# A change to a kernel

A Trainium2 kernel in raw Bass. Each change is traced through the code before it is run; then its result is given, and at the end why.

## The inputs

The reference program's inputs, by name, type and shape:

~~~text
x: float32 [32, 256, 256]
adj: float32 [256, 256]
L0_gnn_weight: float32 [256, 256]
L0_gnn_bias: float32 [256]
L0_ffn_weight: float32 [256, 256]
L1_gnn_Wq: float32 [256, 256]
L1_gnn_Wk: float32 [256, 256]
L1_gnn_Wv: float32 [256, 256]
L1_ffn_W: float32 [7, 160, 160]
L1_ffn_b: float32 [7, 160]
~~~

## The kernel

This version passes the check below. Parts that the changes do not touch are left out, as marked.

~~~python
from contextlib import ExitStack
import concourse.bass as bass
from concourse import mybir
from concourse.alu_op_type import AluOpType as ALU
ACT = mybir.ActivationFunctionType
AX = mybir.AxisListType
F32 = mybir.dt.float32
BF16 = mybir.dt.bfloat16
I32 = mybir.dt.int32
F32R = mybir.dt.float32r
PARTS = ("high", "low")
PRODUCTS = ((0, 0), (0, 1), (1, 0))
P = 128
# ... lines 14 to 24 left out
MARK_COL, MUL_COL, OPCODE_COL = 0, 1, 29
NIBBLES_COL, NIBBLES = 64, 4
OUTPUT_COL, OUTPUT_W = 128, 32
NIB = 16
GE_A, GE_B, GE_OP, GE_RESULT = 0, 1, 30, 2
N_POS_USED = 2
# ... lines 31 to 40 left out
def adj_ffn_kernel(nc, x, adj, adj_turned, gnn_w, gnn_b, ffn_w, wq, wk, wv_turned, mlp, layers, ge, out):
    B, N, D = x.shape
    LAYERS, GE = layers, ge
    NT = N // P
    DT = D // P
    TILES = B * NT
    UB = 2
    UT = UB * NT
    UNITS = B // UB
    UW = UT * D
# ... lines 51 to 54 left out
    SLOTS = CW * CHUNKS // N_POS_USED // P
    GROUP = 16
    GROUPS = TILES // GROUP
# ... lines 58 to 63 stand in the diff
    RELUS = LAYERS - 1
    NF = NIBBLES + 1
    x_rows = x.rearrange("b (h p) d -> p (b h) d", p=P)
# ... lines 67 to 70 left out
    with ExitStack() as ctx:
        def sb(name, shape, dt=F32):
            return ctx.enter_context(nc.sbuf_tensor(name, shape, dt))
        def sem(name):
            return ctx.enter_context(nc.semaphore(name))
        AHEAD = 3
        x_all = sb("x_all", [P, TILES, D])
        xn_all = sb("xn_all", [P, TILES, D])
# ... lines 79 to 81 left out
        ones = sb("ones", [P, P])
# ... lines 83 to 99 left out
        iota_slot = iota_p[:, 0:TILES]
        before = sb("before", [P, P])
        places = sb("places", [P, NIBBLES])
        iota_down = sb("iota_down", [P, NIBBLES * NIB])
        iota_up = sb("iota_up", [P, NIB])
        buf_w = sb("buf_w", [P, UW])
        buf_m = sb("buf_m", [P, UW])
# ... lines 107 to 132 left out
        total_i = sb("total_i", [1, 1], I32)
        found = sb("found", [P, N_POS_USED, SLOTS])
        packed = sb("packed", [P, SLOTS])
        psum = ctx.enter_context(nc.psum_tensor("psum", [P, 8, 512], F32))
        bias_bc = q_rows[:, 0:2, :].rearrange("p t d -> p (t d)").bitcast(F32)
        diagonal = q_rows[:, 2:UT, :].rearrange("p t d -> p (t d)").bitcast(F32).rearrange("p (a i) -> p a i", a=2)
        def tiles(buf):
            return buf[:].rearrange("p (t d) -> p t d", d=D)
        xn_a = [tiles(buf_n), tiles(buf_w)]
        y_t = [b[:].rearrange("p (b e n) -> p b e n", b=UB, e=DT) for b in (buf_m, buf_t)]
# ... lines 143 to 146 left out
        rel_sq = buf_w[:].rearrange("p (b m n) -> p b m n", b=UB, m=NT)
        hit = adj_t[:, 0, :].rearrange("p (t i) -> p t i", t=UT)
        code = adj_t[:, 1, :].rearrange("p (t g) -> p t g", g=NIBBLES)
# ... lines 150 to 165 stand in the diff
        taken = [0]
        def take(n):
            taken[0] += n
            return room[:, taken[0] - n:taken[0]]
        f_rows = take(HALF * P).rearrange("p (s f) -> p s f", f=P)
        f_t = take(CW)
        hid = [[take(CW) for _ in range(CHUNKS)] for _ in range(2)]
        hid_r = [take(CW) for _ in range(2)]
        last_sb = take(CW)
# ... lines 175 to 177 left out
        to_part = take(GROUP * P).rearrange("p (s q) -> p s q", s=GROUP)
        parcels = take(GROUP * (SENT + 1) * TILES).rearrange("p (s f t) -> p s f t", s=GROUP, f=SENT + 1)
        arrived = take((SENT + 1) * TILES).rearrange("p (f t) -> p f t", f=SENT + 1)
        slot_free, slot_row_f = take(SLOTS), take(SLOTS)
        slot_tile, slot_row = take(SLOTS).bitcast(I32), take(SLOTS).bitcast(I32)
        slot_marks = take(SLOTS * OUTPUT_W).rearrange("p (s c) -> p s c", s=SLOTS)
        slot_cols = take(SLOTS * OUTPUT_W).rearrange("p (s c) -> p s c", s=SLOTS)
        nibbles_i = take((NIBBLES + 1) * TILES).bitcast(I32).rearrange("p (f t) -> p f t", t=TILES)
        rows_f = take(NF * ROOM).rearrange("p (f t) -> p f t", f=NF)
        results = take(ROOM // 2).bitcast(BF16)
        to_part_t = take(GROUP * P // 2).bitcast(BF16).rearrange("p (s q) -> p s q", s=GROUP)
# ... lines 189 to 194 stand in the diff
            return rows[:, :, bass.ds(SLOTS * j, SLOTS)] if not isinstance(j, int) else rows[:, :, SLOTS * j:SLOTS * (j + 1)]
        def half(buf, k, b):
            t = UT * k + NT * b
# ... lines 198 to 202 left out
        def after(k, first=0):
            return k >= first if isinstance(k, int) else True
# ... lines 205 to 215 left out
        ln_rows = [sem(f"ln{i}_rows") for i in range(4)]
# ... lines 217 to 226 left out
        summed_ready, q_ready = sem("summed_ready"), sem("q_ready")
# ... lines 228 to 236 left out
        hits_ready, codes_ready, base_ready = sem("hits_ready"), sem("codes_ready"), sem("base_ready")
        base_stored, output_stored, ids_ready = sem("base_stored"), sem("output_stored"), sem("ids_ready")
        source_parcels, rows_known, cols_gathered, marks_ready, cols_scattered = (
            sem("source_parcels"), sem("rows_known"), sem("cols_gathered"), sem("marks_ready"), sem("cols_scattered"))
# ... lines 241 to 247 stand in the diff
        f_ready, all_results, back_onehots = sem("f_ready"), sem("all_results"), sem("back_onehots")
        sent_back, back_step, digit_step = sem("sent_back"), sem("back_step"), sem("digit_step")
        f_turned, f_t_ready = sem("f_turned"), sem("f_t_ready")
        main_done = [sem(f"main{c}_done") for c in range(CHUNKS)]
        hid_ready = [sem(f"hid{c}_ready") for c in range(CHUNKS)]
        rem_done, hid_r_ready = sem("rem_done"), sem("hid_r_ready")
        hid_high = [sem(f"hid{c}_high") for c in range(CHUNKS)]
# ... lines 255 to 261 stand in the diff
        def stand_alone(engine, name):
            if name not in waited:
                waited[name] = sem(f"waited_{name}")
            engine.sem_inc(waited[name], 1)
        Y, G = (1, 2), (3, 4)
# ... lines 267 to 273 stand in the diff
        def _(sp):
            for par in range(2):
                sp.dma_start(unit(x_all, par), unit(x_rows, par)).then_inc(x_loaded[par], 16)
# ... lines 277 to 286 left out
            def store(k):
                sp.wait_ge(base_ready, k + 1)
# ... lines 289 to 298 left out
        def _(pool):
            pool.memset(eps[:], EPS)
            pool.memset(ones[:], 1.0).then_inc(consts_ready, 1)
            pool.memset(ident[:], 0.0).then_inc(zeros_ready, 1)
            pool.memset(before[:], 1.0).then_inc(zeros_ready, 1)
# ... lines 304 to 318 left out
            def add_bias(k):
                pool.wait_ge(ln_rows[0], k + 1)
                pool.tensor_tensor(unit(x_all, k), unit(x_all, k),
                                   bias_bc.unsqueeze(1).to_broadcast([P, UT, D]), ALU.add).then_inc(bias_added, 1)
# ... lines 323 to 340 left out
            def rounded(k):
# ... lines 342 to 347 left out
                ins.then_inc(q_ready, 1)
            def add_rows(k):
                pool.wait_ge(ln_rows[3], k + 1)
                for b in range(UB):
                    ins = pool.tensor_tensor(half(x_all, k, b), half(x_all, k, b), half(xn_all, k, b), ALU.add)
                ins.then_inc(base_ready, 1)
            def pair_squares(k):
                for b in range(UB):
                    pool.wait_ge(sq_ready, UB * k + b + 1)
                    pool.tensor_tensor(rel_sq[:, b, 0], rel_sq[:, b, 0], rel_sq[:, b, 1], ALU.add).then_inc(sq_paired, 1)
# ... lines 358 to 369 left out
            pool.iota(part_id, [[0, 1]], base=OUTPUT_COL // OUTPUT_W, channel_multiplier=COLS,
                      allow_small_or_imprecise_dtypes=True).then_inc(ids_ready, 1)
            at_least_normal(AHEAD - 1)
            rounded(AHEAD - 1)
            def phase_b(k, final=None):
                more = final is None or final + AHEAD < UNITS
                if more:
                    scale_up(k + AHEAD)
                if after(k, 2):
                    add_rows(k - 2)
# ... lines 380 to 387 left out
            with pool.Fori(2, UNITS - AHEAD) as k:
                phase_b(k)
# ... lines 390 to 401 stand in the diff
            pool.wait_ge(base_stored, 16 * UNITS)
            for s in range(SLOTS):
# ... lines 404 to 411 left out
        def _(act):
# ... lines 413 to 418 left out
            def spread(n, k):
# ... lines 420 to 426 left out
                act.activation(std[:, n], squares[:], ACT.Sqrt, scale=1.0 / D, bias=eps[:, 0:1]).then_inc(ln_std[n], 1)
            def scale_rows(n, k):
                act.wait_ge(ln_shift[n], k + 1)
                stand_alone(act, "act")
                for i in range(UT):
                    ins = act.activation(xn_all[:, UT * k + i, :], x_all[:, UT * k + i, :], ACT.Identity,
                                         scale=rstd[:, n, i:i + 1], bias=shift[:, n, i:i + 1])
                ins.then_inc(ln_rows[n], 1)
# ... lines 435 to 469 left out
            def scale_up_halves():
                act.wait_ge(scales_ready, 1)
                for b, scaled in ((0, half_scaled), (1, scaled_ready)):
                    act.activation(buf_w[:, b * BW:(b + 1) * BW], half(xn_all, 0, b).rearrange("p t d -> p (t d)"), ACT.Copy,
                                   scale=fscale_up[:, 0:1]).then_inc(scaled, 1)
            def scale_up(k):
                act.wait_ge(exponent_ready, k)
                act.activation(buf_w[:], unit(xn_all, k).rearrange("p t d -> p (t d)"), ACT.Copy,
                               scale=fscale_up[:, 0:1]).then_inc(scaled_ready, 1)
            def rows_b(k):
                act.wait_ge(ln_shift[2], k)
                stand_alone(act, "act")
                for i in range(UT):
                    ins = act.activation(xn_b[:, i, :], x_all[:, UT * k + i, :], ACT.Identity,
                                         scale=rstd[:, 2, i:i + 1], bias=shift[:, 2, i:i + 1])
                ins.then_inc(ln_rows[2], 1)
# ... lines 486 to 507 left out
            def root_norm(k):
                act.wait_ge(ss_done, k + 1)
                act.activation(std[:, 0], psum[:, SS, 0:UT], ACT.Sqrt).then_inc(norm_ready, 1)
# ... lines 511 to 582 left out
            def move_part(g):
                act.wait_ge(part_turned, g + 1)
                if after(g, 1):
                    act.wait_ge(sent_back, g)
                act.copy(to_part_t.rearrange("p s q -> p (s q)"),
                         psum[:, TURN[0]:TURN[-1] + 1, :].rearrange("p b c -> p (b c)")).then_inc(part_moved, 1)
# ... lines 589 to 605 stand in the diff
            act.wait_ge(most_int, 1)
            longest = act.value_load(most_i[0:1, 0:1])
            with act.If(SLOTS * P < total):
# ... lines 609 to 612 left out
                with act.If(GROUP < longest):
                    with act.Fori(1, GROUPS) as g:
                        with act.If(GROUP * g < longest):
# ... lines 616 to 622 left out
        def _(pe):
            def idle_turns(bank, count):
                for _ in range(count):
                    pe.matmul(psum[:, bank, 0:P], ident[:], ident[:], start=True, stop=True)
# ... lines 627 to 630 left out
            def y_part(k, par):
                pe.wait_ge(ln_rows[0], k + 1)
# ... lines 633 to 652 left out
            def spread_amax(of, nth):
                pe.wait_ge(amax_spread, nth)
                pe.matmul(psum[:, AMAX[of], 0:P], ones[:], diagonal[:, of], start=True, stop=True).then_inc(amax_all, 1)
# ... lines 656 to 673 left out
            def turn_q(k):
                if after(k, 1):
                    pe.wait_ge(q_ready, k + 1)
                    pe.wait_ge(q_t_ready, k)
                for b in range(UB):
                    bank = psum[:, QT if after(k, 1) else HALF_QT[b], :].bitcast(BF16)
                    if not after(k, 1):
                        pe.wait_ge((half_q, q_ready)[b], 1)
# ... lines 682 to 797 left out
            def mlp_block(j):
# ... lines 799 to 843 left out
                pe.matmul(psum[:, LAST, 0:CW], w6_r[:], hid_r[HID % 2], start=False, stop=True,
                          skip_group_check=True).then_inc(last_done, 1)
                pe.wait_ge(last_ready, j + 1)
# ... lines 847 to 865 stand in the diff
            def turn_part(g):
                pe.wait_ge(back_onehots, 3 * (g + 1))
                if after(g, 1):
                    pe.wait_ge(part_moved, g)
                per = 512 // P
                for i in range(GROUP):
                    mm = pe.transpose(psum[:, TURN[i // per], i % per * P:(i % per + 1) * P], to_part[:, i, :], ident[:])
                mm.then_inc(part_turned, 1)
            def send_back(g):
                pe.wait_ge(part_moved, g + 1)
                if after(g, 1):
                    pe.wait_ge(back_step, 5 * g)
                per = 512 // TILES
                for i in range(GROUP):
# ... lines 880 to 886 stand in the diff
            longest = pe.value_load(most_i[0:1, 0:1])
            with pe.If(GROUP < longest):
                with pe.Fori(1, GROUPS) as g:
                    with pe.If(GROUP * g < longest):
                        send(g)
            mlp_block(0)
            pe.wait_ge(total_int, 1)
            total = pe.value_load(total_i[0:1, 0:1])
            with pe.If(SLOTS * P < total):
# ... lines 896 to 901 left out
                with pe.If(GROUP < longest):
                    with pe.Fori(1, GROUPS) as g:
                        with pe.If(GROUP * g < longest):
# ... lines 905 to 907 left out
        def _(dve):
# ... lines 909 to 924 left out
            def normalise(n, k, dst):
# ... lines 926 to 931 left out
                ins.then_inc(ln_rows[n], 1)
            def mean(n, k):
                dve.tensor_scalar(nmean[:], sums[:], -1.0 / D, None, ALU.mult).then_inc(ln_moments[n], 1)
            def scale_and_shift(n, k):
                dve.wait_ge(ln_std[n], k + 1)
                if after(k, 1):
                    dve.wait_ge(ln_rows[n], k)
                dve.reciprocal(rstd[:, n], std[:, n]).then_inc(ln_rstd[n], 1)
                dve.wait_ge(ln_rstd[n], k + 1)
                if n == 2:
                    dve.scalar_tensor_tensor(out=shift[:, n], in0=mv[:, :, 0], scalar=-1.0, in1=rstd[:, n],
                                             op0=ALU.mult, op1=ALU.mult).then_inc(ln_shift[n], 1)
                else:
                    dve.tensor_tensor(shift[:, n], nmean[:], rstd[:, n], ALU.mult).then_inc(ln_shift[n], 1)
# ... lines 946 to 956 left out
            def spread_out(of, nth):
                dve.wait_ge(amax_parts, nth)
                dve.wait_ge(consts_ready, 2)
                dve.tensor_scalar(diagonal[:, of], ident[:], amax_p[:, of:of + 1], None, ALU.mult).then_inc(amax_spread, 1)
            def most_of_all(of, nth):
                dve.wait_ge(amax_all, nth)
                dve.tensor_reduce(amax[:, of:of + 1], psum[:, AMAX[of], 0:P], AX.X, ALU.max).then_inc(amax_ready, 1)
            def weight_scale():
# ... lines 965 to 970 left out
                dve.tensor_scalar(fscale[:, 1:2], finv[:, 1:2], FP8_MAX, None, ALU.mult).then_inc(wq_step, 1)
            def weight_exponents():
                dve.wait_ge(wq_step, 3)
                dve.tensor_scalar(wa, w_flat, fscale[:, 1:2], MAGIC_SHIFT, ALU.mult, ALU.mult).then_inc(wq_step, 1)
                dve.wait_ge(wq_step, 4)
                exponents(wb, wa).then_inc(wq_step, 1)
            def weight_rounded():
# ... lines 978 to 980 left out
                dve.scalar_tensor_tensor(out=wa, in0=w_flat, scalar=fscale[:, 1:2], in1=wb,
                                         op0=ALU.mult, op1=ALU.add).then_inc(wq_step, 1)
# ... lines 983 to 1053 left out
            dve.tensor_scalar(fscale_up[:], finv[:, 0:1], FP8_MAX, MAGIC_SHIFT, ALU.mult, ALU.mult).then_inc(scales_ready, 1)
            dve.tensor_scalar(fscale[:, 0:1], finv[:, 0:1], FP8_MAX, None, ALU.mult).then_inc(scales_ready, 1)
# ... lines 1056 to 1059 left out
            dve.tensor_tensor(fout[:], finv[:, 0:1], finv[:, 1:2], ALU.mult).then_inc(scale_step, 1)
            def take_exponents(k):
                dve.wait_ge(scaled_ready, k + 1)
                if after(k, 1):
                    dve.wait_ge(q_ready, k)
                exponents(buf_m[:], buf_w[:]).then_inc(exponent_ready, 1)
            def add_magic(k):
                dve.wait_ge(magic_ready, k + 1)
                dve.scalar_tensor_tensor(out=buf_t[:], in0=unit(xn_all, k).rearrange("p t d -> p (t d)"),
                                         scalar=fscale[:, 0:1], in1=buf_m[:],
                                         op0=ALU.mult, op1=ALU.add).then_inc(summed_ready, 1)
            def first_half_rows():
                dve.wait_ge(half_scaled, 1)
                exponents(half_of(buf_m, 0), half_of(buf_w, 0)).then_inc(half_step, 1)
                dve.wait_ge(half_step, 1)
                at_least(half_of(buf_m, 0)).then_inc(half_step, 1)
                dve.wait_ge(half_step, 2)
                dve.scalar_tensor_tensor(out=half_of(buf_t, 0), in0=half(xn_all, 0, 0).rearrange("p t d -> p (t d)"),
                                         scalar=fscale[:, 0:1], in1=half_of(buf_m, 0),
                                         op0=ALU.mult, op1=ALU.add).then_inc(half_step, 1)
# ... lines 1080 to 1082 left out
            def second_half_rows():
                dve.wait_ge(scaled_ready, 1)
                exponents(half_of(buf_m, 1), half_of(buf_w, 1)).then_inc(exponent_ready, 1)
                dve.wait_ge(exponent_ready, 1)
                at_least(half_of(buf_m, 1)).then_inc(magic_ready, 1)
                dve.wait_ge(magic_ready, 1)
                dve.scalar_tensor_tensor(out=half_of(buf_t, 1), in0=half(xn_all, 0, 1).rearrange("p t d -> p (t d)"),
                                         scalar=fscale[:, 0:1], in1=half_of(buf_m, 1),
                                         op0=ALU.mult, op1=ALU.add).then_inc(summed_ready, 1)
                dve.wait_ge(summed_ready, 1)
                dve.tensor_tensor(q_rows[:, NT:UT, :].rearrange("p t d -> p (t d)"), half_of(buf_t, 1), half_of(buf_m, 1),
                                  ALU.subtract).then_inc(q_ready, 1)
            def first_magic(k):
                take_exponents(k)
                dve.wait_ge(exponent_ready, k + 1)
                at_least(buf_m[:]).then_inc(magic_ready, 1)
            def first_rounded(k):
# ... lines 1100 to 1103 left out
                dve.tensor_tensor(q_rows[:].rearrange("p t d -> p (t d)"), buf_t[:], buf_m[:], ALU.subtract).then_inc(q_ready, 1)
# ... lines 1105 to 1107 left out
            def add_ffn(k):
                for b in range(UB):
                    dve.wait_ge(ffn_done, UB * k + b + 1)
                    dve.scalar_tensor_tensor(out=half(x_all, k, b), in0=psum[:, FFN[b], :].rearrange("p (h d) -> p h d", h=NT),
                                             scalar=fout[:, 0:1], in1=half(x_all, k, b),
                                             op0=ALU.mult, op1=ALU.add).then_inc(x2_added, 1)
                dve.wait_ge(x2_added, UB * (k + 1))
            def mask_relations(k, b):
# ... lines 1116 to 1119 left out
                dve.tensor_tensor(rel_32[:, b], psum[:, REL[b], :].rearrange("p (m n) -> p m n", m=NT), adj_nat[:],
                                  ALU.mult).then_inc(rel_masked, 1)
            def add_att(k):
# ... lines 1123 to 1125 left out
                for b in range(UB):
                    for h in range(NT):
                        i = b * NT + h
                        ins = dve.scalar_tensor_tensor(
                            out=tile_of(x_all, k, i), in0=psum[:, ATT[b], h * D:(h + 1) * D],
                            scalar=rstd[:, 0, i:i + 1], in1=tile_of(x_all, k, i), op0=ALU.mult, op1=ALU.add,
# ... lines 1132 to 1134 left out
            def hits(k):
                dve.wait_ge(ln_rows[3], k + 1)
                if after(k, 1):
                    dve.wait_ge(codes_ready, k)
                dve.scalar_tensor_tensor(
                    out=hit, in0=unit(xn_all, k)[:, :, NIBBLES_COL:NIBBLES_COL + NIBBLES * NIB], scalar=0.5,
                    in1=iota_down[:].unsqueeze(1).to_broadcast([P, UT, NIBBLES * NIB]),
                    op0=ALU.is_gt, op1=ALU.mult).then_inc(hits_ready, 1)
            def first_hits(k):
                dve.wait_ge(hits_ready, k + 1)
                dve.tensor_reduce(unit(code, k), hit.rearrange("p t (g i) -> p t g i", g=NIBBLES),
                                  AX.X, ALU.max).then_inc(codes_ready, 1)
# ... lines 1147 to 1152 stand in the diff
            def low_xt(k):
                for b in range(UB):
                    dve.wait_ge(xt_moved, UB * k + b + 1)
# ... lines 1156 to 1177 left out
            def phase_b(k, final=None):
                nxt = final is None or final + 1 < UNITS
                nxt2 = final is None or final + 2 < UNITS
                more = final is None or final + AHEAD < UNITS
                if after(k, 1):
                    finish(k - 1)
                low_qk(k, 0)
                low_qk(k, 1)
                if more:
# ... lines 1187 to 1192 stand in the diff
                low_v(k, 0)
# ... lines 1194 to 1199 stand in the diff
                if nxt2:
                    statistics(2, k + 2)
                if after(k, 2):
                    hits(k - 2)
                if nxt2:
                    aggregate(2, k + 2)
                if after(k, 2):
# ... lines 1207 to 1212 stand in the diff
                phase_b(k)
            for k in range(UNITS - AHEAD, UNITS):
                phase_b(k, final=k)
            add_att(UNITS - 1)
# ... lines 1217 to 1249 stand in the diff
            dve.wait_ge(place_step, 3)
            dve.tensor_scalar(place_i[:, 1], place_i[:, 0], P.bit_length() - 1, None,
                              ALU.logical_shift_right).then_inc(place_step, 1)
            dve.wait_ge(place_step, 4)
            dve.tensor_scalar(place_i[:, 0], place_i[:, 0], P - 1, None, ALU.bitwise_and).then_inc(place_step, 1)
            dve.wait_ge(place_step, 5)
# ... lines 1256 to 1263 stand in the diff
            def equal(out, slot_values, values):
                return dve.tensor_tensor(out, slot_values.unsqueeze(2).to_broadcast(out.shape),
# ... lines 1266 to 1290 stand in the diff
                dve.wait_ge(parcels_sent, g + 1)
                came = psum[:, ARRIVE, 0:(SENT + 1) * TILES].rearrange("p (f t) -> p f t", f=SENT + 1)
                if after(g, 1):
                    dve.wait_ge(parcels_in, g)
                    dve.tensor_tensor(arrived, came, arrived, ALU.add).then_inc(parcels_in, 1)
                else:
                    dve.tensor_copy(arrived, came).then_inc(parcels_in, 1)
            def low_layer(l, nth):
# ... lines 1299 to 1305 stand in the diff
            for l in (0, 1):
                low_layer(l, l + 1)
            take_in(0)
            dve.wait_ge(most_int, 1)
            longest = dve.value_load(most_i[0:1, 0:1])
            with dve.If(GROUP < longest):
                with dve.Fori(1, GROUPS) as g:
                    with dve.If(GROUP * g < longest):
# ... lines 1314 to 1317 left out
            dve.tensor_copy(nibbles_i[:, NIBBLES], arrived[:, 0]).then_inc(unpack_step, 1)
            dve.wait_ge(unpack_step, 1)
            for f in range(NIBBLES):
                dve.tensor_scalar(nibbles_i[:, f], nibbles_i[:, NIBBLES], (NIB.bit_length() - 1) * f, NIB - 1,
                                  ALU.logical_shift_right, ALU.bitwise_and).then_inc(unpack_step, 1)
            dve.tensor_copy(rows_f[:, NIBBLES, 0:TILES], arrived[:, 1]).then_inc(unpack_step, 1)
            dve.wait_ge(unpack_step, 1 + NIBBLES)
            dve.tensor_copy(rows_f[:, 0:NIBBLES, 0:TILES], nibbles_i[:, 0:NIBBLES]).then_inc(unpack_step, 1)
            dve.wait_ge(unpack_step, 3 + NIBBLES)
            dve.wait_ge(zeroed, 1)
            dve.wait_ge(mlp_loaded, 16)
            def slot_rows():
                dve.tensor_scalar(slot_tile, nibbles_i[:, NIBBLES, 0:SLOTS], TILE_STEP.bit_length() - 1, (P * COLS).bit_length() - 1,
                                  ALU.logical_shift_right, ALU.logical_shift_left).then_inc(unpack_step, 1)
                dve.tensor_scalar(slot_free, arrived[:, SENT, 0:SLOTS], 0.0, float(2 * ROWS),
                                  ALU.is_equal, ALU.mult).then_inc(unpack_step, 1)
                dve.wait_ge(unpack_step, 5 + NIBBLES)
                dve.tensor_tensor(slot_row_f, arrived[:, SENT, 0:SLOTS], slot_free, ALU.add).then_inc(unpack_step, 1)
                dve.wait_ge(unpack_step, 6 + NIBBLES)
                dve.tensor_tensor(slot_row, slot_row_f, slot_tile, ALU.add).then_inc(rows_known, 1)
            def mark_slots():
                dve.wait_ge(clip_step, 2)
# ... lines 1340 to 1347 stand in the diff
            def mlp_block(j):
                if after(j, 1):
                    dve.wait_ge(f_turned, j)
# ... lines 1351 to 1360 left out
                for l in range(RELUS):
                    def main_relu(c):
                        dve.wait_ge(main_done[c], RELUS * j + l + 1)
                        dve.tensor_scalar(hid[l % 2][c], psum[:, MAIN[l % 2][c], 0:CW], b_main[:, l:l + 1], 0.0,
                                          ALU.add, ALU.max).then_inc(hid_ready[c], 1)
# ... lines 1366 to 1383 left out
                ins.then_inc(clip_step, 1)
                dve.wait_ge(clip_step, 4 * j + 1)
                dve.tensor_scalar(found[:], found[:], INT_MAGIC, INT_MAGIC, ALU.add, ALU.subtract).then_inc(clip_step, 1)
                if not after(j, 1):
                    mark_slots()
                dve.wait_ge(clip_step, 4 * j + 2)
                dve.scalar_tensor_tensor(out=packed[:], in0=found[:, 1], scalar=float(NIB), in1=found[:, 0],
                                         op0=ALU.mult, op1=ALU.add).then_inc(clip_step, 1)
                dve.wait_ge(clip_step, 4 * j + 3)
                into = results[:, bass.ds(SLOTS * j, SLOTS)] if not isinstance(j, int) else results[:, 0:SLOTS]
                dve.tensor_scalar(into, packed[:], 1.0, None, ALU.add).then_inc(clip_step, 1)
            def take_back(g):
                if after(g, 1):
                    dve.wait_ge(back_step, 5 * g)
                equal(sel[0], group(iota_slot, g), slot_of).then_inc(back_onehots, 1)
                equal(to_tile[0], group(place[:, 1], g), iota_slot).then_inc(back_onehots, 1)
                if after(g, 1):
                    dve.wait_ge(part_turned, g)
                equal(to_part, group(place[:, 0], g), iota_p[:]).then_inc(back_onehots, 1)
                dve.wait_ge(sent_back, g + 1)
                came = psum[:, BACK[0]:BACK[-1] + 1, :].rearrange("p b (s t) -> p (b s) t", t=TILES)
                prod_s = prod.rearrange("p (s t) -> p s t", s=GROUP)
                dve.wait_ge(back_onehots, 3 * (g + 1))
                dve.tensor_tensor(prod_s, came, to_tile[0], ALU.mult).then_inc(back_step, 1)
                dve.wait_ge(back_step, 5 * g + 1)
                dve.tensor_reduce(got_back.unsqueeze(2), prod_s, AX.X, ALU.add).then_inc(back_step, 1)
                dve.wait_ge(back_step, 5 * g + 2)
                prod_t = prod.rearrange("p (t s) -> p t s", s=GROUP)
# ... lines 1412 to 1420 stand in the diff
                dve.tensor_scalar(digit_i[:, 2], result, -1.0, None, ALU.add).then_inc(digit_step, 1)
                dve.wait_ge(digit_step, 2)
                dve.tensor_scalar(digit_i[:, 0], digit_i[:, 2], SIGN_BIT | (NIB - 1), None, ALU.bitwise_and).then_inc(digit_step, 1)
                dve.tensor_scalar(digit_i[:, 1], digit_i[:, 2], NIB.bit_length() - 1, None,
# ... lines 1425 to 1428 left out
                shape = [P, TILES, N_POS_USED, NIB]
                marks = onehot.rearrange("p (t c) -> p t c", t=TILES)
                dve.tensor_tensor(marks.rearrange("p t (a i) -> p t a i", a=N_POS_USED), digit.unsqueeze(3).to_broadcast(shape),
                                  iota_up[:].unsqueeze(1).unsqueeze(1).to_broadcast(shape), ALU.is_equal).then_inc(digit_step, 1)
                dve.wait_ge(digit_step, 6)
                cols = x_all[:, :, OUTPUT_COL:OUTPUT_COL + OUTPUT_W]
                dve.scalar_tensor_tensor(out=cols, in0=marks, scalar=2.0, in1=cols,
                                         op0=ALU.mult, op1=ALU.add).then_inc(digit_step, 1)
            mlp_block(0)
            dve.wait_ge(total_int, 1)
# ... lines 1439 to 1499 left out
~~~

## The check

Each version is built for the chip and then run in the instruction-level simulator with its race detector on. The run must end, and the outputs must be finite and agree with the reference within bounds. A version can fail by a data race, a semaphore race, a deadlock, NaN or inf, wrong values, a read of memory that it has not written, or a refusal by the build. The simulator fills memory that was never written with NaN and refuses most reads of bytes that still belong to an earlier tile.

## Change 1, to the kernel above

~~~diff
--- before.py
+++ after.py
@@ -58,6 +58,8 @@
     SENT = 2
     TILE_STEP = NIB ** NIBBLES
     HALF = SLOTS // 2
+    EARLY = (UNITS - 4) * UT
+    QUARTERS = 4
     BLOCKS = -(-TILES // SLOTS)
     ROOM = BLOCKS * SLOTS
     HID = LAYERS - 2
@@ -150,16 +152,17 @@
         feats = gnn_w_sb[:].rearrange("p e d -> p (e d)")[:, 0:NF * TILES].rearrange("p (f t) -> p f t", f=NF)
         free = ffn_w_sb[:].rearrange("p e d -> p (e d)")
         mask = free[:, 0:2 * TILES].rearrange("p (a t) -> p a t", a=2)
-        pos, slot_of, back_sum, result = (free[:, i * TILES:(i + 1) * TILES] for i in (2, 3, 4, 5))
+        pos, slot_of = (free[:, i * TILES:(i + 1) * TILES] for i in (2, 3))
+        sent_of = free[:, 4 * TILES:(4 + SENT) * TILES].rearrange("p (f t) -> p f t", f=SENT)
         part_id = free[:, 6 * TILES:6 * TILES + 1]
+        sent, sent_late = (free[:, 6 * TILES + 1 + i * SENT * GROUP:6 * TILES + 1 + (i + 1) * SENT * GROUP]
+                           .rearrange("p (s f) -> p s f", f=SENT) for i in (0, 1))
         small = adj_nat[:].rearrange("p m n -> p (m n)")
-        sent_of = small[:, 0:SENT * TILES].rearrange("p (f t) -> p f t", f=SENT)
         place_i = small[:, 2 * TILES:4 * TILES].bitcast(I32).rearrange("p (a s) -> p a s", a=2)
         place = small[:, 4 * TILES:6 * TILES].rearrange("p (a s) -> p a s", a=2)
         used = small[:, 6 * TILES:7 * TILES]
-        sent = small[:, 7 * TILES:7 * TILES + SENT * GROUP].rearrange("p (s f) -> p s f", f=SENT)
-        got_back = small[:, 7 * TILES + SENT * GROUP:7 * TILES + (SENT + 1) * GROUP]
-        sel = [b[:].rearrange("p (s t) -> p s t", s=GROUP) for b in (buf_w, buf_m)]
+        got_back = small[:, 7 * TILES:7 * TILES + GROUP]
+        sel = [b[:].rearrange("p (s t) -> p s t", s=GROUP) for b in (buf_m, buf_w)]
         to_tile = [b[:].rearrange("p (s t) -> p s t", s=GROUP) for b in (buf_t, buf_n)]
         prod = buf_r[:]
         room = xn_all[:].rearrange("p t d -> p (t d)")
@@ -189,6 +192,7 @@
         digit_i = take(3 * TILES).bitcast(I32).rearrange("p (a t) -> p a t", a=3)
         digit = take(N_POS_USED * TILES).rearrange("p (t a) -> p t a", a=N_POS_USED)
         onehot = take(TILES * OUTPUT_W)
+        back_sum, result = take(TILES), take(TILES)
         def unit(buf, k):
             return buf[:, bass.ds(UT * k, UT), :] if not isinstance(k, int) else buf[:, UT * k:UT * (k + 1), :]
         def block_of(rows, j):
@@ -241,7 +245,7 @@
         mask_step, feats_step, slots_step = sem("mask_step"), sem("feats_step"), sem("slots_step")
         counted, most_step, most_int, total_int = sem("counted"), sem("most_step"), sem("most_int"), sem("total_int")
         sums_done, place_step, zeroed = sem("sums_done"), sem("place_step"), sem("zeroed")
-        part_distance, part_onehots = sem("part_distance"), sem("part_onehots")
+        part_distance, part_onehots, early_sent_step = sem("part_distance"), sem("part_onehots"), sem("early_sent_step")
         pick_step, onehots, parcels_ready = sem("pick_step"), sem("onehots"), sem("parcels_ready")
         parcels_sent, parcels_in, all_arrived = sem("parcels_sent"), sem("parcels_in"), sem("all_arrived")
         part_turned, part_moved, unpack_step = sem("part_turned"), sem("part_moved"), sem("unpack_step")
@@ -255,7 +259,7 @@
         hid_low = [sem(f"hid{c}_low") for c in range(CHUNKS)]
         layer_high, layer_low = sem("layer_high"), sem("layer_low")
         last_done, last_ready, last_turned = sem("last_done"), sem("last_ready"), sem("last_turned")
-        clip_step, final_step = sem("clip_step"), sem("final_step")
+        clip_step = sem("clip_step")
         def rows_of(w):
             return w.rearrange("(t p) d -> p t d", p=P)
         waited = {}
@@ -267,7 +271,7 @@
         QT, QK, FFN, VB, REL, XT, ATT, SS = 0, (1, 2), (3, 4), (5, 6), (1, 2), (3, 4), (5, 6), 7
         PREP = 7
         MAIN, RB, LAST, FT = ((1, 2, 3, 4), (1, 2, 6, 7)), 5, 0, 6
-        COUNTS, ARRIVE, TURN, BACK = 0, 5, (1, 2, 3, 4), (5, 6)
+        COUNTS, BASES, ARRIVE, TURN, BACK = 0, 6, 5, (1, 2, 3, 4), (5, 6)
         AMAX, HALF_QT = (6, 5), (0, 5)
         block = ctx.enter_context(nc.Block())
         @block.sync
@@ -390,12 +394,11 @@
             for k in range(UNITS - AHEAD, UNITS):
                 phase_b(k, final=k)
             add_rows(UNITS - 2)
-            add_rows(UNITS - 1)
-            pool.wait_ge(feats_step, 3)
+            pool.wait_ge(pick_step, 3)
             pool.memset(results, 0.0)
-            pool.memset(result, 0.0)
             pool.memset(rows_f[:, :, TILES:ROOM], 0.0)
             pool.memset(f_rows, 0.0).then_inc(zeroed, 1)
+            add_rows(UNITS - 1)
             def row_at(s):
                 return bass.IndirectOffsetOnAxis(ap=slot_row[:, s:s + 1], axis=0)
             pool.wait_ge(rows_known, 1)
@@ -589,17 +592,14 @@
             for l in (0, 1):
                 high_layer(l)
             act.wait_ge(place_step, 7)
-            for h in range(2):
-                some = range(h * GROUP // 2, (h + 1) * GROUP // 2)
+            for h in range(QUARTERS):
+                some = range(h * GROUP // QUARTERS, (h + 1) * GROUP // QUARTERS)
                 for i in some:
                     ins = act.activation(to_part[:, i, :], iota_p[:], ACT.Abs, scale=-1.0, bias=place[:, 0, i:i + 1])
                 ins.then_inc(part_distance, 1)
                 act.wait_ge(part_distance, h + 1)
                 part = to_part[:, some[0]:some[-1] + 1]
                 act.activation(part, part, ACT.Relu, scale=-1.0, bias=ones[:, 0:1]).then_inc(part_onehots, 1)
-            act.wait_ge(ids_ready, 1)
-            act.wait_ge(onehots, 1)
-            act.activation(parcels[:, :, SENT, :], to_tile[0], ACT.Copy, scale=part_id).then_inc(source_parcels, 1)
             mlp_block(0)
             act.wait_ge(total_int, 1)
             total = act.value_load(total_i[0:1, 0:1])
@@ -847,19 +847,22 @@
                 for s in range(HALF):
                     mm = pe.transpose(psum[:, FT, s * P:(s + 1) * P], last_sb[:, s * P:(s + 1) * P], ident[:])
                 mm.then_inc(last_turned, 1)
-            pe.wait_ge(counted, 1)
+            pe.wait_ge(counted, 2)
             counts = pos[:, TILES - 1:TILES]
-            pe.matmul(psum[:, COUNTS, 0:1], before[:], counts, start=True, stop=True)
+            pe.matmul(psum[:, BASES, 0:1], before[:], counts, start=True, stop=True).then_inc(sums_done, 1)
             pe.matmul(psum[0:TILES, COUNTS, 1:2], ones[:, 0:TILES], counts, start=True, stop=True)
             pe.matmul(psum[0:1, COUNTS, P:2 * P], counts, ident[:], start=True, stop=True).then_inc(sums_done, 1)
             def send(g):
-                pe.wait_ge(part_onehots, g + 2)
+                if after(g, 1):
+                    pe.wait_ge(part_onehots, g + QUARTERS)
                 pe.wait_ge(source_parcels, g + 1)
                 if after(g, 1):
                     pe.wait_ge(parcels_in, g)
                 for i in range(GROUP):
-                    if i % (GROUP // 2) == 0:
-                        pe.wait_ge(parcels_ready, 2 * g + i // (GROUP // 2) + 1)
+                    if i % (GROUP // QUARTERS) == 0:
+                        if not after(g, 1):
+                            pe.wait_ge(part_onehots, i // (GROUP // QUARTERS) + 1)
+                        pe.wait_ge(parcels_ready, QUARTERS * g + i // (GROUP // QUARTERS) + 1)
                     mm = pe.matmul(psum[:, ARRIVE, 0:(SENT + 1) * TILES], to_part[:, i, :],
                                    parcels[:, i].rearrange("p f t -> p (f t)"), start=i == 0, stop=i == GROUP - 1)
                 mm.then_inc(parcels_sent, 1)
@@ -880,7 +883,7 @@
                     mm = pe.matmul(psum[:, BACK[i // per], i % per * TILES:(i % per + 1) * TILES],
                                    to_part_t[:, i, :], results[:, 0:TILES], start=True, stop=True)
                 mm.then_inc(sent_back, 1)
-            idle_turns(SS, 34)
+            idle_turns(SS, 22)
             send(0)
             idle_turns(SS, 10)
             pe.wait_ge(most_int, 1)
@@ -1147,6 +1150,65 @@
             def nibbles(k):
                 hits(k)
                 first_hits(k)
+            def xn_col(c, some):
+                return xn_all[:, some, c]
+            early, late = slice(0, EARLY), slice(EARLY, TILES)
+            def masks(some, nth):
+                dve.tensor_scalar(mask[:, 0, some], xn_col(MUL_COL, some), 0.5, None, ALU.is_ge).then_inc(mask_step, 1)
+                dve.wait_ge(mask_step, nth)
+                dve.scalar_tensor_tensor(out=mask[:, 1, some], in0=xn_col(MARK_COL, some), scalar=0.5, in1=mask[:, 0, some],
+                                         op0=ALU.is_ge, op1=ALU.mult).then_inc(mask_step, 1)
+                dve.wait_ge(mask_step, nth + 1)
+            def slots(some, nth):
+                dve.tensor_tensor(slot_of[:, some], pos[:, some], mask[:, 1, some], ALU.mult).then_inc(slots_step, 1)
+                dve.wait_ge(slots_step, nth)
+            def by_tile(some):
+                return feats[:, 0:NIBBLES, some].rearrange("p f t -> p t f")
+            def decode(some, nth):
+                dve.tensor_scalar(by_tile(some), code[:, some], -1.0, float(NIB), ALU.mult, ALU.add).then_inc(feats_step, 1)
+                dve.wait_ge(feats_step, nth)
+                dve.scalar_tensor_tensor(out=by_tile(some), in0=code[:, some], scalar=0.0, in1=by_tile(some),
+                                         op0=ALU.is_gt, op1=ALU.mult).then_inc(feats_step, 1)
+                dve.tensor_copy(sent_of[:, 1, some], xn_col(OPCODE_COL, some)).then_inc(feats_step, 1)
+            def encode(some, nth):
+                dve.wait_ge(feats_step, nth)
+                dve.tensor_tensor(by_tile(some), by_tile(some),
+                                  places[:].unsqueeze(1).to_broadcast([P, some.stop - some.start, NIBBLES]),
+                                  ALU.mult).then_inc(feats_step, 1)
+                dve.wait_ge(feats_step, nth + 2)
+                dve.wait_ge(ids_ready, 1)
+                dve.tensor_reduce(sent_of[:, 0, some], feats[:, :, some].rearrange("p f t -> p t f"),
+                                  AX.X, ALU.add).then_inc(feats_step, 1)
+            def pick(some):
+                dve.tensor_tensor(sel[0][:, :, some], iota_slot[:, 0:GROUP].unsqueeze(2).to_broadcast([P, GROUP, some.stop - some.start]),
+                                  slot_of[:, some].unsqueeze(1).to_broadcast([P, GROUP, some.stop - some.start]),
+                                  ALU.is_equal).then_inc(pick_step, 1)
+            def sent_parts(some, of):
+                shape = [P, of.stop - of.start, SENT, some.stop - some.start]
+                return dve.tensor_tensor(parcels[:, of, 0:SENT, some], sel[0][:, of, some].unsqueeze(2).to_broadcast(shape),
+                                         sent_of[:, :, some].unsqueeze(1).to_broadcast(shape), ALU.mult)
+            def early_masks():
+                dve.wait_ge(codes_ready, UNITS - 4)
+                masks(early, 1)
+                dve.tensor_tensor_scan(pos[:, early], ones[:, early], mask[:, 1, early], 0.0, ALU.mult, ALU.add).then_inc(counted, 1)
+                dve.wait_ge(counted, 1)
+                slots(early, 1)
+            def early_codes():
+                decode(early, 1)
+            def early_features():
+                encode(early, 2)
+            def early_sel():
+                dve.wait_ge(q_ready, UNITS)
+                dve.wait_ge(base_ready, UNITS - 4)
+                pick(early)
+                dve.wait_ge(pick_step, 1)
+                dve.wait_ge(feats_step, 5)
+                sent_parts(early, slice(0, GROUP // 2)).then_inc(early_sent_step, 1)
+            def early_parcels():
+                sent_parts(early, slice(GROUP // 2, GROUP)).then_inc(early_sent_step, 1)
+            def early_sent():
+                dve.wait_ge(early_sent_step, 2)
+                dve.tensor_reduce(sent, parcels[:, :, 0:SENT, early], AX.X, ALU.add).then_inc(early_sent_step, 1)
             def finish(k):
                 add_att(k)
                 mean(3, k)
@@ -1187,6 +1249,10 @@
                     take_exponents(k + AHEAD)
                 if nxt2:
                     add_ffn(k + 2)
+                if final == UNITS - 2:
+                    early_masks()
+                if final == UNITS - 1:
+                    early_sel()
                 mask_relations(k, 0)
                 if after(k, 1):
                     scale_and_shift(3, k - 1)
@@ -1194,6 +1260,10 @@
                 mask_relations(k, 1)
                 if more:
                     add_magic(k + AHEAD)
+                if final == UNITS - 2:
+                    early_codes()
+                if final == UNITS - 1:
+                    early_parcels()
                 low_v(k, 1)
                 if nxt:
                     low_xt(k + 1)
@@ -1207,6 +1277,10 @@
                     first_hits(k - 2)
                 if nxt2:
                     scale_and_shift(2, k + 2)
+                if final == UNITS - 2:
+                    early_features()
+                if final == UNITS - 1:
+                    early_sent()
             for k in range(2):
                 phase_b(k)
             with dve.Fori(2, UNITS - AHEAD) as k:
@@ -1217,33 +1291,18 @@
             moments(3, UNITS - 1, nth=0)
             nibbles(UNITS - 2)
             normalise(3, UNITS - 1, lambda i: xn_all[:, UT * (UNITS - 1) + i, :])
+            dve.wait_ge(ln_rows[3], UNITS)
+            masks(late, 3)
+            dve.tensor_tensor_scan(pos[:, late], ones[:, late], mask[:, 1, late], pos[:, EARLY - 1:EARLY],
+                                   ALU.mult, ALU.add).then_inc(counted, 1)
             nibbles(UNITS - 1)
-            def xn_col(c):
-                return xn_all[:, :, c]
-            dve.tensor_scalar(mask[:, 0], xn_col(MUL_COL), 0.5, None, ALU.is_ge).then_inc(mask_step, 1)
-            dve.wait_ge(mask_step, 1)
-            dve.scalar_tensor_tensor(out=mask[:, 1], in0=xn_col(MARK_COL), scalar=0.5, in1=mask[:, 0],
-                                     op0=ALU.is_ge, op1=ALU.mult).then_inc(mask_step, 1)
-            dve.wait_ge(mask_step, 2)
-            dve.tensor_tensor_scan(pos, ones[:, 0:TILES], mask[:, 1], 0.0, ALU.mult, ALU.add).then_inc(counted, 1)
-            dve.wait_ge(counted, 1)
-            dve.tensor_tensor(slot_of, pos, mask[:, 1], ALU.mult).then_inc(slots_step, 1)
+            dve.wait_ge(counted, 2)
+            slots(late, 2)
+            pick(late)
             dve.wait_ge(codes_ready, UNITS)
-            by_tile = feats[:, 0:NIBBLES, :].rearrange("p f t -> p t f")
-            dve.tensor_scalar(by_tile, code, -1.0, float(NIB), ALU.mult, ALU.add).then_inc(feats_step, 1)
-            dve.wait_ge(feats_step, 1)
-            dve.scalar_tensor_tensor(out=by_tile, in0=code, scalar=0.0, in1=by_tile,
-                                     op0=ALU.is_gt, op1=ALU.mult).then_inc(feats_step, 1)
-            dve.tensor_copy(sent_of[:, 1, :], xn_col(OPCODE_COL)).then_inc(feats_step, 1)
-            dve.wait_ge(feats_step, 2)
-            dve.tensor_tensor(by_tile, by_tile, places[:].unsqueeze(1).to_broadcast([P, TILES, NIBBLES]),
-                              ALU.mult).then_inc(feats_step, 1)
-            dve.wait_ge(feats_step, 4)
-            dve.wait_ge(ids_ready, 1)
-            dve.tensor_reduce(sent_of[:, 0, :], feats.rearrange("p f t -> p t f"), AX.X, ALU.add).then_inc(feats_step, 1)
+            decode(late, 6)
             dve.wait_ge(sums_done, 1)
-            dve.tensor_copy(total_i[:], psum[0:1, COUNTS, 1:2]).then_inc(total_int, 1)
-            dve.tensor_copy(packed[:, 0:1], psum[:, COUNTS, 0:1]).then_inc(place_step, 1)
+            dve.tensor_copy(packed[:, 0:1], psum[:, BASES, 0:1]).then_inc(place_step, 1)
             dve.tensor_scalar(used, iota_slot, pos[:, TILES - 1:TILES], None, ALU.is_le).then_inc(place_step, 1)
             dve.wait_ge(place_step, 1)
             dve.tensor_scalar(place_i[:, 0], iota_slot, packed[:, 0:1], -1.0, ALU.add, ALU.add).then_inc(place_step, 1)
@@ -1256,8 +1315,9 @@
             dve.tensor_scalar(place, place_i, 1.0, None, ALU.add).then_inc(place_step, 1)
             dve.wait_ge(place_step, 6)
             dve.tensor_tensor(place[:, 0], place[:, 0], used, ALU.mult).then_inc(place_step, 1)
-            dve.wait_ge(slots_step, 1)
-            dve.wait_ge(feats_step, 5)
+            encode(late, 7)
+            dve.wait_ge(pick_step, 2)
+            dve.wait_ge(feats_step, 10)
             dve.wait_ge(place_step, 7)
             def group(row, g):
                 return row[:, bass.ds(GROUP * g, GROUP)] if not isinstance(g, int) else row[:, GROUP * g:GROUP * (g + 1)]
@@ -1266,25 +1326,30 @@
                                          values.unsqueeze(1).to_broadcast(out.shape), ALU.is_equal)
             def send(g, which):
                 if after(g, 1):
-                    dve.wait_ge(pick_step, 3 * g)
-                    dve.wait_ge(parcels_ready, 2 * g)
-                equal(sel[which], group(iota_slot, g), slot_of).then_inc(pick_step, 1)
-                dve.wait_ge(pick_step, 3 * g + 1)
-                if after(g, 1):
+                    dve.wait_ge(pick_step, 3 * g + 1)
+                    dve.wait_ge(parcels_ready, QUARTERS * g)
+                    equal(sel[which], group(iota_slot, g), slot_of).then_inc(pick_step, 1)
+                    dve.wait_ge(pick_step, 3 * g + 2)
                     dve.wait_ge(parcels_sent, g)
-                dve.tensor_tensor(parcels[:, :, 0:SENT], sel[which].unsqueeze(2).to_broadcast([P, GROUP, SENT, TILES]),
-                                  sent_of.unsqueeze(1).to_broadcast([P, GROUP, SENT, TILES]), ALU.mult).then_inc(pick_step, 1)
-                dve.wait_ge(pick_step, 3 * g + 2)
-                dve.tensor_reduce(sent, parcels[:, :, 0:SENT], AX.X, ALU.add).then_inc(pick_step, 1)
+                    dve.tensor_tensor(parcels[:, :, 0:SENT], sel[which].unsqueeze(2).to_broadcast([P, GROUP, SENT, TILES]),
+                                      sent_of.unsqueeze(1).to_broadcast([P, GROUP, SENT, TILES]), ALU.mult).then_inc(pick_step, 1)
+                    dve.wait_ge(pick_step, 3 * g + 3)
+                    dve.tensor_reduce(sent, parcels[:, :, 0:SENT], AX.X, ALU.add).then_inc(pick_step, 1)
+                else:
+                    sent_parts(late, slice(0, GROUP)).then_inc(early_sent_step, 1)
+                    dve.wait_ge(early_sent_step, 4)
+                    dve.tensor_reduce(sent_late, parcels[:, :, 0:SENT, late], AX.X, ALU.add).then_inc(pick_step, 1)
+                    dve.wait_ge(pick_step, 3)
+                    dve.tensor_tensor(sent, sent, sent_late, ALU.add).then_inc(pick_step, 1)
                 equal(to_tile[which], group(place[:, 1], g), iota_slot).then_inc(onehots, 1)
-                dve.wait_ge(pick_step, 3 * g + 3)
+                dve.wait_ge(pick_step, 3 * g + 4)
                 dve.wait_ge(onehots, g + 1)
                 if after(g, 1):
                     equal(to_part, group(place[:, 0], g), iota_p[:]).then_inc(part_onehots, 1)
-                    dve.tensor_scalar(parcels[:, :, SENT, :], to_tile[which], part_id, None, ALU.mult).then_inc(source_parcels, 1)
-                for h in range(2):
-                    some = slice(h * GROUP // 2, (h + 1) * GROUP // 2)
-                    shape = [P, GROUP // 2, SENT, TILES]
+                dve.tensor_scalar(parcels[:, :, SENT, :], to_tile[which], part_id, None, ALU.mult).then_inc(source_parcels, 1)
+                for h in range(QUARTERS):
+                    some = slice(h * GROUP // QUARTERS, (h + 1) * GROUP // QUARTERS)
+                    shape = [P, GROUP // QUARTERS, SENT, TILES]
                     dve.tensor_tensor(parcels[:, some, 0:SENT], to_tile[which][:, some].unsqueeze(2).to_broadcast(shape),
                                       sent[:, some].unsqueeze(3).to_broadcast(shape), ALU.mult).then_inc(parcels_ready, 1)
             def take_in(g):
@@ -1299,7 +1364,8 @@
                 dve.wait_ge(layer_high, nth)
                 low(mm_parts[l % 2][1], w_mm[:, l, :], mm_parts[l % 2][0], layer_low)
             send(0, 0)
-            dve.wait_ge(sums_done, 1)
+            dve.wait_ge(sums_done, 2)
+            dve.tensor_copy(total_i[:], psum[0:1, COUNTS, 1:2]).then_inc(total_int, 1)
             dve.tensor_reduce(most[0:1], psum[0:1, COUNTS, P:2 * P], AX.X, ALU.max).then_inc(most_step, 1)
             dve.wait_ge(most_step, 1)
             dve.tensor_copy(most_i[0:1], most[0:1]).then_inc(most_int, 1)
@@ -1340,8 +1406,8 @@
                 shape = [P, SLOTS, N_POS_USED, NIB]
                 dve.tensor_tensor(slot_marks.rearrange("p s (a i) -> p s a i", a=N_POS_USED),
                                   found[:].rearrange("p a s -> p s a").unsqueeze(3).to_broadcast(shape),
-                                  iota_up[:].unsqueeze(1).unsqueeze(1).to_broadcast(shape), ALU.is_equal).then_inc(final_step, 1)
-                dve.wait_ge(final_step, 1)
+                                  iota_up[:].unsqueeze(1).unsqueeze(1).to_broadcast(shape), ALU.is_equal).then_inc(unpack_step, 1)
+                dve.wait_ge(unpack_step, 7 + NIBBLES)
                 dve.wait_ge(cols_gathered, 16 * SLOTS)
                 dve.scalar_tensor_tensor(out=slot_cols, in0=slot_marks, scalar=2.0, in1=slot_cols,
                                          op0=ALU.mult, op1=ALU.add).then_inc(marks_ready, 1)
@@ -1412,9 +1478,12 @@
                 dve.tensor_tensor(prod_t, sel[0].rearrange("p s t -> p t s"),
                                   got_back.unsqueeze(1).to_broadcast([P, TILES, GROUP]), ALU.mult).then_inc(back_step, 1)
                 dve.wait_ge(back_step, 5 * g + 3)
-                dve.tensor_reduce(back_sum.unsqueeze(2), prod_t, AX.X, ALU.add).then_inc(back_step, 1)
-                dve.wait_ge(back_step, 5 * g + 4)
-                dve.tensor_tensor(result, result, back_sum, ALU.add).then_inc(back_step, 1)
+                if after(g, 1):
+                    dve.tensor_reduce(back_sum.unsqueeze(2), prod_t, AX.X, ALU.add).then_inc(back_step, 1)
+                    dve.wait_ge(back_step, 5 * g + 4)
+                    dve.tensor_tensor(result, result, back_sum, ALU.add).then_inc(back_step, 1)
+                else:
+                    dve.tensor_reduce(result.unsqueeze(2), prod_t, AX.X, ALU.add).then_inc(back_step, 2)
             def all_rows_marked():
                 dve.drain().then_inc(digit_step, 1)
                 dve.wait_ge(digit_step, 1)
~~~

### Trace

1. The diff, in order.
- Constants: `EARLY`, `QUARTERS`.
- Views: `sent_of`, `sent` and the new `sent_late` move to `free` (`ffn_w_sb`). `sel` becomes (buf_m, buf_w). `got_back` shifts in `small`. `back_sum` and `result` move to the end of `room` (xn_all).
- Semaphores: `early_sent_step` in, `final_step` out.
- Banks: `BASES` = 6.
- pool: memsets wait for `pick_step` 3 and precede `add_rows(UNITS - 1)`; the `result` memset goes.
- act: `to_part` in quarters; source parcels leave it.
- pe: `counted` 2, `sums_done` twice, quarter waits, 22 idle turns.
- dve: early helpers in phases UNITS-2 and UNITS-1, a late tail, a new `send`, `total_i` later, `unpack_step` in `mark_slots`, `take_back(0)` writing `result` directly.

2. Sizes. FFN views a 512-column bank as (h d), and `sel` views UT*D columns as GROUP*TILES. The two-bank forms give NT=2, D=256, UT=4, so TILES=64, UNITS=16, EARLY=48. `free` has 512 columns; `sent_late` ends at 6*64+1+64=449, which fits. `small` ends at 7*64+16=464 of 512.

3. Room. CHUNKS=4 from MAIN, and the transposes of `last_sb` agree with CW=128*HALF. The memset of `rows_f[:, :, TILES:ROOM]` needs ROOM>64, which suggests CW=384, SLOTS=6, ROOM=66. Up to `last_sb` the takes are 384+384+3072+768+384=4992. Three left-out lines may take h more. `to_part` ends at 7040+h and `parcels` at 10112+h. The remaining old takes are 4675, total 14787+h, so the passing version has h at most 1597. The two new takes add 128, giving 14915+h against 16384. That fits unless h is 1470 to 1597; lines 175 to 177 are left out, so a small doubt remains.

4. Do early parcels destroy live xn_all? `parcels` ends at most at 11709, and unit 12 starts at 12288, so only units below 12 are touched. Their readers are `add_rows`, closed by `dve.wait_ge(base_ready, UNITS - 4)`, and DVE's own hits, masks and opcode copy, closed by `codes_ready` 12, `mask_step` 2 and `feats_step` 5. Pool reaches base_ready 12 in phase 13 with `add_rows(11)`, so DVE in phase 15 does not block for ever.

5. `sel[0]` in buf_m in phase 15: pool's rounding reads buf_m. `dve.wait_ge(q_ready, UNITS)` covers all 16 units. `rel_sq` occupies buf_w, not buf_m, so the swap keeps the pair squares intact. adj_nat is still read by `mask_relations`, but the early code writes only `free`, `feats` and buf_m besides parcels. `part_id` already lies in the weight buffer before phase B, and the ffn of unit 15 is taken in at phase 13.

6. Counters.
- mask_step: 1, 2, then 3, 4, waited at each.
- counted: 1, 2.
- feats_step: early decode 1, 2, 3; encode waits 2, raises 4, waits 4, raises 5. Late: 6, wait 6, 7, 8; encode waits 7, raises 9, waits 9, raises 10; the wait is 10.
- early_sent_step: 1, 2, reduce 3, late product 4, wait 4.
- pick_step: 1, 2, late reduce 3, sum 4, and `3 * g + 4` is 4. At g=1: wait 4, 5, 6, 7, wait 7. At g=2: wait 7, up to 10.
All same-engine reads after writes have such a wait, one of the cures that the Trainium skill's VectorE page gives (the automatic DRAIN after each op alone does not make them safe).

7. Late scan: does it read a ready seed? `pos[:, EARLY - 1:EARLY]` was waited for by `counted` 1. Units 12 to 15 of xn_all are covered by `dve.wait_ge(ln_rows[3], UNITS)`. PE reads column 63 after `counted` 2, and no instruction rewrites it.

8. Bank 6 for BASES: earlier users are VB and ATT. DVE's `add_att(15)` precedes the LN3 chain and the second `counted`, so PE's write is ordered after it. DVE then reads bank 6 while PE writes bank 0. The Trainium skill's PSUM page makes collisions a matter of one bank and quadrant, and these banks differ. `total_i` and `most` read bank 0 after `sums_done` 2; PE's next bank-0 writer, LAST, needs DVE's relus, which come later.

9. `sums_done` at 1: only the first PE increment can meet it first, since matmuls complete in program order. `total_int` now follows `send(0)`, but its printed waiters come after their `mlp_block(0)`, and DVE signals before its own. No cycle.

10. Quarters. ACT raises `part_onehots` to 4; PE waits 1 to 4 for i=0, 4, 8, 12, and parcels_ready 1 to 4. For g=1 the wait is 5, the DVE's one, issued only after `parcels_sent` 1. `parcels_ready` reaches 8 at the end of g=1, and the waits 4g+1 to 4g+4 match. The source row is written by DVE for every g, once each, with `ids_ready` and `onehots` waited for. ACT's `to_part` write, which lies within units 4 to 8, follows place_step 7, which follows DVE's base_ready wait.

11. Pool's reorder. Memsets after pick_step 3: DVE has by then waited for feats_step 10 and codes_ready 16, so the late xn reads are over. `results` ends at most near 12992, and `add_rows(15)` reads from 15360, so delaying it loses nothing. Can the pool deadlock? pick_step 3 needs the DVE, PE `sums_done` 1 and ids, none of which needs base_ready 16. Closed.

12. `zeroed` no longer implies add_rows(15) is done. Which later DVE writes depended on that? The `cols` update of x_all. `mark_slots` in `mlp_block(0)` waits `cols_gathered`. The gather itself stands in left-out lines, but the marks need gathered base rows. The pool's printed `wait_ge(base_stored, 16 * UNITS)` follows add_rows(15), and SP's store waits base_ready. `take_back` comes after `mlp_block(0)`, so it is ordered too, provided the gather stands behind that wait. Earlier DVE writes such as `rows_f` stay below unit 13, whose add is ordered before by the phase-15 pair squares.

13. `mark_slots`: unpack_step reads 1, 5, 6, 7, then 8, 9, 10 in `slot_rows`, so the mark is 11 = 7+NIBBLES. This matches. The semaphore total stays level (one in, one out).

14. `take_back(0)`: `result` is fully written before use, so its memset is not missed. back_step goes 3, then +2 to 5, and g=1 waits 5. Is an increment of 2 legal? The Trainium skill's overview says compute semaphores increment by 1. The printed `then_inc` takes a number, and no wait depends on 4 for g=0. Whether the builder rejects 2 is not shown, so a small doubt for a refusal stays.

15. Operands: `sent_parts` has three free dims, like the old [GROUP, SENT, TILES] product; the slices 48 and 16 only shorten the last one. Sums of one-hot terms split into early and late parts stay the same values.

16. Weighing: every traced counter and reuse closes. The riskiest access is the early parcels write into xn_all, closed by `dve.wait_ge(base_ready, UNITS - 4)`. Remaining doubts are the increment of 2 and the left-out takes of `room`, both refusals if real. The forecast is a pass.

Verdict before the run: it passes the check (chance of passing: 82 in 100).

### Result

The version passed the check. It also gave the right result on a Trainium2 chip.

## Why change 1 passed

A near version failed with a data race:

~~~text
PsumBankConflict: PSUM bank conflict (core 0): DVE READ(psum) and the earlier PE WRITE(psum) both use PSUM bank 0, partitions 0-31, and nothing orders them: the earlier instruction is PE instruction #2120 and engine DVE is only synchronized with PE instructions through #2119.
Prior Instruction I-1991 :  PE Matmult out=[dt.float32@psum_set+1:[[4096, 64], [1, 1]]] in=[dt.float32@ffn_w_sb_set+191:[[512, 128], [1, 1]], dt.float32@ones_set:[[128, 128], [1, 64]]] start_tensor_calc=True stop_tensor_calc=True tile_size=(128, 64) tile_position=(0, 0) 
[cut]
~~~

From that version to this one:

~~~diff
--- before.py
+++ after.py
@@ -272,5 +272,5 @@
         PREP = 7
         MAIN, RB, LAST, FT = ((1, 2, 3, 4), (1, 2, 6, 7)), 5, 0, 6
-        COUNTS, ARRIVE, TURN, BACK = 0, 5, (1, 2, 3, 4), (5, 6)
+        COUNTS, BASES, ARRIVE, TURN, BACK = 0, 6, 5, (1, 2, 3, 4), (5, 6)
         AMAX, HALF_QT = (6, 5), (0, 5)
         block = ctx.enter_context(nc.Block())
@@ -850,5 +850,5 @@
             pe.wait_ge(counted, 2)
             counts = pos[:, TILES - 1:TILES]
-            pe.matmul(psum[:, COUNTS, 0:1], before[:], counts, start=True, stop=True).then_inc(sums_done, 1)
+            pe.matmul(psum[:, BASES, 0:1], before[:], counts, start=True, stop=True).then_inc(sums_done, 1)
             pe.matmul(psum[0:TILES, COUNTS, 1:2], ones[:, 0:TILES], counts, start=True, stop=True)
             pe.matmul(psum[0:1, COUNTS, P:2 * P], counts, ident[:], start=True, stop=True).then_inc(sums_done, 1)
@@ -1303,5 +1303,5 @@
             decode(late, 6)
             dve.wait_ge(sums_done, 1)
-            dve.tensor_copy(packed[:, 0:1], psum[:, COUNTS, 0:1]).then_inc(place_step, 1)
+            dve.tensor_copy(packed[:, 0:1], psum[:, BASES, 0:1]).then_inc(place_step, 1)
             dve.tensor_scalar(used, iota_slot, pos[:, TILES - 1:TILES], None, ALU.is_le).then_inc(place_step, 1)
             dve.wait_ge(place_step, 1)
~~~

The easiest place to break is the split of `sums_done`. DVE now goes on after the first of three PE matmuls: `dve.wait_ge(sums_done, 1)` is met by the `before[:]` product alone, while the `ones[:, 0:TILES]` product and the `counts, ident[:]` product may still be writing bank 0.

`BASES` = 6 keeps this right. DVE's copy into `packed[:, 0:1]` reads bank 6, and the two later matmuls write bank 0. The reads of bank 0, into `total_i` and `most`, stand behind `dve.wait_ge(sums_done, 2)`.

The near version put the first product in `COUNTS`, bank 0, and read it there after the same wait. Its message names a DVE read against PE instruction #2120, with DVE synchronized only through #2119. The printed instruction I-1991, with `ones_set` as stationary operand and output `psum_set+1`, is the `psum[0:TILES, COUNTS, 1:2]` matmul. The columns differ, but the bank and partitions 0-31 are shared.

The deciding rule is in both the message and the Trainium skill's PSUM page: two engines must be kept apart by bank and quadrant, not by address. Before the change, the single increment came from the last matmul for all readers. The near version on a chip: not run.

The trace in hindsight. Step 8 decided it, with step 9: DVE reads bank 6 while PE writes bank 0, and bank 0 is read only after `sums_done` 2. Step 8's list of the earlier users of bank 6 is incomplete: `AMAX` = (6, 5) also puts the `spread_amax` product there, and DVE's `most_of_all` reads it before phase B, so the order that the step claims still holds. The pass settles two doubts: the left-out lines in step 3 leave room for 14915+h columns within 16384, and the increment of 2 in step 14 builds, although the skill's overview says compute semaphores increment by 1. Step 12 rested partly on left-out lines, for the gather and for the pair squares in Pool's phase 15; step 3 derived CW=384 from a suggestion, not a printed value.

To carry over. When a wait is moved forward to the first of several matmuls, check that the bank and quadrant it reads are not written by the matmuls still outstanding, even in other columns. Give the early result its own bank and keep the full wait for the rest.
